# A change to a kernel

A Trainium2 kernel in raw Bass. Each change is traced through the code before it is run; then its result is given, and at the end why.

## The inputs

From the reference program:

~~~python
kernel_name = 'mk_gnn_preln_d2_gnn_r8_5f0a21'
~~~

The reference program's inputs, by name, type and shape:

~~~text
x: float32 [1250, 512]
src: int32 [20000]
dst: int32 [20000]
edge_type_2: int32 [20000]
node_vec1: float32 [1250, 1]
L0_gnn_f_w1: float32 [64, 16]
L0_gnn_f_b1: float32 [16]
L0_gnn_f_w2: float32 [16, 16]
L0_gnn_f_b2: float32 [16]
L0_gnn_s1_w: float32 [4, 16, 512]
L0_gnn_s1_b: float32 [4, 512]
L0_gnn_b1_w: float32 [4, 16, 512]
L0_gnn_b1_b: float32 [4, 512]
L0_gnn_wq: float32 [4, 512, 512]
L0_gnn_bq: float32 [4, 512]
L0_gnn_wk: float32 [4, 512, 512]
L0_gnn_bk: float32 [4, 512]
L0_gnn_wv: float32 [4, 512, 512]
L0_gnn_bv: float32 [4, 512]
L0_gnn_wo: float32 [4, 512, 512]
L0_gnn_bo: float32 [4, 512]
L0_gnn_s2_w: float32 [4, 16, 512]
L0_gnn_s2_b: float32 [4, 512]
L0_gnn_b2_w: float32 [4, 16, 512]
L0_gnn_b2_b: float32 [4, 512]
L0_gnn_m_w1: float32 [4, 512, 512]
L0_gnn_m_b1: float32 [4, 512]
L0_gnn_m_w2: float32 [4, 512, 512]
L0_gnn_m_b2: float32 [4, 512]
L1_gnn_basis1: float32 [30, 512, 512]
L1_gnn_att1: float32 [2, 30]
L1_gnn_gate_w1: float32 [2, 512, 1]
L1_gnn_root1: float32 [512, 512]
L1_gnn_bias1: float32 [512]
L1_gnn_basis2: float32 [30, 512, 512]
L1_gnn_att2: float32 [2, 30]
L1_gnn_gate_w2: float32 [2, 512, 1]
L1_gnn_root2: float32 [512, 512]
L1_gnn_bias2: float32 [512]
~~~

## The kernel

This version passes the check below. Parts that the changes do not touch are left out, as marked.

~~~python
import math
import concourse.bass as bass
from concourse import mybir
from contextlib import ExitStack
def gnn_kernel(nc, x_in, src, dst, edge_type, noise,
               f_w1, f_b1, f_w2, f_b2, s1_w, s1_b, b1_w, b1_b, wq, bq, wk, bk, wv, bv, wo, bo,
               s2_w, s2_b, b2_w, b2_b, m_w1, m_b1, m_w2, m_b2,
               basis1, att1, gate_w1, root1, bias1, basis2, att2, gate_w2, root2, bias2, out,
               edge_table, x_lat, score_bias, adj, rel_w, h_rgcn):
    fp32, f32r, bf16, f16 = mybir.dt.float32, mybir.dt.float32r, mybir.dt.bfloat16, mybir.dt.float16
    i32, i16 = mybir.dt.int32, mybir.dt.int16
    ALU, ACT, AX = mybir.AluOpType, mybir.ActivationFunctionType, mybir.AxisListType
    N, D = x_in.shape
    E = src.shape[0]
    T = 125
    NT = N // T
    W = 2 * T
    NP = N // W
    LAYERS = wq.shape[0]
    C = f_w2.shape[0]
    F2 = f_w1.shape[0]
    H = D // 128
    SW = 1254
    SB = SW // 3
# ... lines 25 to 29 left out
    EC = -(-E // 128)
    NB = 2 * NT
    GE = 256
    NG = (EC * 128 + NB * (GE - 1)) // GE
    TC = NG * GE // 128
    R, B = att1.shape
    QL = 8
    Q = D // 4
    ctx = ExitStack()
    with ctx:
# ... lines 40 to 65 left out
        class Map:
            def __init__(self, at):
                self.at = at
            def __call__(self, name, shape, dt=fp32):
                size = 2 if dt in (bf16, f16, i16) else 4
                for n in shape[1:]:
                    size *= n
                t = nc.alloc_sbuf_tensor_at(name, shape, dt, offset=self.at)
                self.at += (size + 31) // 32 * 32
                assert self.at <= END, (name, self.at, END)
                return t
# ... lines 77 to 82 left out
        SCRATCH0 = m.at
        cond3 = m("cond3", [96, N], f32r)
        SCRATCH = m.at
        TOP = END // 64 * 64 - 5 * 4 * D * 2
# ... lines 87 to 91 left out
        AHEAD = TOP - 2 * 4 * 4 * D - 3 * 4 * 2 * D
# ... lines 93 to 142 left out
        yr = [m(f"yr{i}", [T, 2, D]) for i in range(2)]
        rT_hi = [m(f"rT_hi{i}", [128, 4, W], f32r) for i in range(2)]
        rT_lo = [m(f"rT_lo{i}", [128, 4, W], f32r) for i in range(2)]
        m = Map(RG)
        adj16 = [m(f"adj16{i}", [T, NB, T], i16) for i in range(2)]
        adj_hi = [m(f"adj_hi{i}", [T, NB, T], f32r) for i in range(2)]
        adj_lo = m("adj_lo", [T, NB, T], f32r)
        res = [m(f"res{i}", [T, D]) for i in range(2)]
        xres = [m(f"xres{i}", [T, D]) for i in range(2)]
        m = Map(BASE)
        src_i, dst_i, typ_i = m("src_i", [128, EC], i32), m("dst_i", [128, EC], i32), m("typ_i", [128, EC], i32)
        dst_f, typ_f, tile_f = m("dst_f", [128, EC]), m("typ_f", [128, EC]), m("tile_f", [128, EC])
        bucket = m("bucket", [128, EC])
        bucket_id = m("bucket_id", [128, NB])
        mask = m("mask", [128, NB, EC], bf16)
        lower = m("lower", [128, 128], bf16)
# ... lines 159 to 165 stand in the diff
        pos_hi = m("pos_hi", [128, EC])
        row_i = m("row_i", [128, EC], i32)
        payload = m("payload", [128, EC, 2])
        empty = m("empty", [128, TC * 2])
        group_no = m("group_no", [1, NG])
        group_ge = m("group_ge", [1, NG, NB])
# ... lines 172 to 175 left out
        fw1 = m("fw1", [F2, C])
        fw2 = m("fw2", [C, C])
        fb = m("fb", [C, 4])
        z1 = m("z1", [C, N])
        z2 = m("z2", [C, N])
        assert m.at <= SCRATCH0
        m = Map(SCRATCH)
        group_tile = m("group_tile", [1, NG], i32)
        table = m("table", [128, TC, 2])
        basis_t = [m(f"basis_t{i}", [4 * B, QL, D]) for i in range(3)]
        att_z = [m(f"att_z{l}", [4 * B, 15 + 128]) for l in range(2)]
        w_out = [m(f"w_out{i}", [128, D]) for i in range(2)]
# ... lines 188 to 204 stand in the diff
                self.sem = ctx.enter_context(nc.semaphore(name))
                self.setup, self.layer, self.unit = setup, layer, unit
        def value(s, where, i):
# ... lines 208 to 210 left out
        def wait(eng, s, where, i):
            eng.wait_ge(s.sem, value(s, where, i))
        pe_end = Signal("pe_end", 3, 3)
        act_end = Signal("act_end", 3, 3)
        dve_end = Signal("dve_end", 3, 3)
        pool_end = Signal("pool_end", 3, 3)
        ENDS = (pe_end, act_end, dve_end, pool_end)
        def phase_begins(eng, where, i):
            for s in ENDS:
                wait(eng, s, where, i)
        x_loaded = [Signal(f"x_loaded{i}", (4, 3)[i], (5, 3)[i], 16) for i in range(2)]
        var_ready = Signal("var_ready", 7, 10)
        rstd_ready = Signal("rstd_ready", 7, 10)
# ... lines 224 to 230 stand in the diff
        mod_ps = Signal("mod_ps", 0, 20)
        y_ready = Signal("y_ready", 0, 20)
        yT_ps = Signal("yT_ps", 0, 20)
# ... lines 234 to 273 left out
        x_stored = [Signal(f"x_stored{i}", (3, 2)[i], (3, 2)[i], 16) for i in range(2)]
# ... lines 275 to 284 left out
        basis_in = [plain(f"basis_in{i}") for i in range(3)]
        w_stored = [plain(f"w_stored{i}") for i in range(2)]
# ... lines 287 to 318 left out
        def bank_of(groups, s, i):
            return 4 + groups.index((s, i)) % 4
        def bank_free(eng, groups, s, i, lay):
            n = groups.index((s, i))
            if n >= 4:
                wait(eng, groups[n - 4][0], lay, groups[n - 4][1])
        RC = 2 * EC
        NRC = NB * EC // RC
# ... lines 327 to 332 stand in the diff
        def _(sp):
            def load_mods(where, index, pair):
                for t, (w, b) in zip(mod_raw, pair):
                    sp.dma_start(t[0:C, :], w[bass.ds(index, 1), :, :].rearrange("a p d -> (a p) d"))\
                        .then_inc(mod_raw_in.sem, 16)
                    sp.dma_start(t[C:C + 1, :], b[bass.ds(index, 1), :]).then_inc(mod_raw_in.sem, 16)
            def load_w(where, index, w, n):
# ... lines 340 to 342 left out
                sp.dma_start(w_raw[:], w[bass.ds(index, 1), :, :].rearrange("a (c p) d -> p (a c) d", p=128))\
                    .then_inc(w_in.sem, 16)
            sp.wait_ge(edge_pads, 3)
            full = E // EC
            for t, a in ((src_i, src), (dst_i, dst), (typ_i, edge_type)):
                sp.dma_start(t[0:full, :], a[0:full * EC].rearrange("(p c) -> p c", c=EC)).then_inc(edges_in, 16)
                sp.dma_start(t[full:full + 1, 0:E - full * EC],
                             a[full * EC:E].rearrange("(p c) -> p c", p=1)).then_inc(edges_in, 16)
# ... lines 351 to 358 left out
            for l, a in enumerate((gate_w1, gate_w2)):
                r0 = 4 * LAYERS * H - 2 * R * 4 + R * 4 * l
                sp.dma_start(rows_all[r0:r0 + R * 4, :],
                             a.rearrange("r (c p) a -> (r c) (p a)", p=128)).then_inc(fw_in, 16)
            sp.wait_ge(att_zeroed, 2)
            for l, att in enumerate((att1, att2)):
                for r in range(R):
                    for ii in range(4):
                        col = 15 + 64 * r + 16 * ii
                        sp.dma_start(att_z[l][ii * B:(ii + 1) * B, col:col + 1],
# ... lines 369 to 375 stand in the diff
                rows = (basis1, basis2)[l].rearrange("b (i q) d -> i b q d", q=Q)
# ... lines 377 to 382 stand in the diff
            sp.dma_start(table[:].rearrange("p c k -> p (c k)"),
                         edge_table.rearrange("(p c) k -> p (c k)", c=TC)).then_inc(table_in, 16)
            for t in range(NT):
                sp.wait_ge(count_t_done, t + 1)
                if t == 0:
                    for p in range(2):
# ... lines 389 to 394 stand in the diff
            for i in range(2):
                sp.wait_ge(sbias_stored[i], 16 * NT // 2)
            with sp.Fori(0, LAYERS) as lay:
                def load_x(p):
                    sp.dma_start(x_slot[p % 2][:], pair_rows(x_lat, p)).then_inc(x_loaded[p % 2].sem, 16)
                phase_begins(sp, lay, -1)
                for p in range(2):
                    wait(sp, x_stored[p], lay, -1)
# ... lines 403 to 434 left out
                for p in range(NP):
                    wait(sp, x_done, lay, 2 * p + 1)
                    sp.dma_start(pair_rows(x_lat, p), x_slot[p % 2][:]).then_inc(x_stored[p % 2].sem, 16)
                    if p + 2 < NP:
                        wait(sp, x_stored[p % 2], lay, p // 2)
# ... lines 440 to 445 left out
            wait(sp, x_stored[0], "final", -1)
            wait(sp, x_stored[1], "final", -1)
            weights = [(rel_w[l, 0, :, :], rel_w[l, 1, :, :], root) for l, root in enumerate((root1, root2))]
            def load_r(l, n):
                if 3 * l + n:
                    sp.wait_ge(r_w_lo, 3 * l + n)
                sp.dma_start(w_rawr[:], weights[l][n].rearrange("(c p) d -> p c d", p=128)).then_inc(r_w_in, 16)
# ... lines 453 to 455 left out
            for l, bias in enumerate((bias1, bias2)):
# ... lines 457 to 489 left out
                for t in range(NT):
# ... lines 491 to 493 left out
                    sp.dma_start(adj16[t % 2][:], adj[t, :, :, :]).then_inc(r_adj_in[t % 2], 16)
                    if t >= 2:
                        store_result(t - 2)
                    if l:
                        sp.dma_start(xres[t % 2][:], x_lat[T * t:T * (t + 1), :]).then_inc(r_xres_in[t % 2], 16)
                    elif t in (1, 3, 5):
                        load_r(1, t // 2)
                store_result(NT - 2)
                store_result(NT - 1)
            for i in range(2):
                sp.wait_ge(r_out_stored[i], 16 * NT)
        @block.gpsimd
        def _(pool):
# ... lines 507 to 509 left out
            for l in range(2):
                pool.memset(att_z[l][:], 0.0).then_inc(att_zeroed, 1)
# ... lines 512 to 541 left out
            pool.drain().then_inc(pool_end.sem, 1)
            phase_begins(pool, "setup", 0)
            pool.drain().then_inc(pool_end.sem, 1)
# ... lines 545 to 547 left out
            pool.drain().then_inc(pool_end.sem, 1)
            with pool.Fori(0, LAYERS) as lay:
# ... lines 550 to 552 left out
                pool.drain().then_inc(pool_end.sem, 1)
# ... lines 554 to 559 left out
                pool.drain().then_inc(pool_end.sem, 1)
# ... lines 561 to 563 left out
                pool.drain().then_inc(pool_end.sem, 1)
# ... lines 565 to 568 left out
        def _(pe):
# ... lines 570 to 572 left out
            for c in range(NRC):
                if c >= 2:
                    pe.wait_ge(rank_out, c - 1)
                    pe.wait_ge(tot_out, c - 1)
                cols = mask_f[:, c * RC:(c + 1) * RC]
                pe.matmul(PS[:, c % 2, 0:RC], lower[:], cols, start=True, stop=True)
                pe.matmul(PS[:, 2 + c % 2, 0:RC], ones_b[:], cols, start=True, stop=True).then_inc(rank_ps, 1)
# ... lines 580 to 582 left out
            pe.wait_ge(sin_done, 1)
            for j, (c0, cn) in enumerate(CH):
                z = pe.matmul(PS[0:C, 4 + j, 0:cn], fw1[:], ph[:, c0:c0 + cn], start=True, stop=True)
# ... lines 586 to 607 stand in the diff
                pe.wait_ge(hot_ready, 2 * it + (b + 1))
                if not first:
                    pe.wait_ge(group_out, 2 * it + (b - 1))
                for h in range(2):
                    for j in range(3):
                        g = pe.matmul(PS[0:T, 3 * b + j, 0:SB], dst_hot[b][:, h, 0:T],
                                      src_hot[b][:, h, SB * j:SB * (j + 1)], start=(h == 0), stop=(h == 1))
                g.then_inc(count_ps, 1)
            for b in range(2):
                group_counts(0, b, True)
            with pe.Fori(1, NG // 2) as it:
                for b in range(2):
                    group_counts(it, b, False)
            pe.drain().then_inc(pe_end.sem, 1)
            phase_begins(pe, "setup", 1)
            for t in range(NT):
                pe.wait_ge(csum_ready, t + 1)
                if t >= 2:
                    pe.wait_ge(cnt1_ready, t - 1)
                for k in range(NT):
# ... lines 628 to 633 stand in the diff
                if i % 10:
                    wait(pe, y_ready, lay, i - 1)
                else:
# ... lines 637 to 673 left out
            with pe.Fori(0, LAYERS) as lay:
# ... lines 675 to 711 left out
                pe.drain().then_inc(pe_end.sem, 1)
# ... lines 713 to 755 left out
                pe.drain().then_inc(pe_end.sem, 1)
# ... lines 757 to 794 left out
                pe.drain().then_inc(pe_end.sem, 1)
            phase_begins(pe, "final", -1)
            counts_large = pe.value_load(large_flag[0:1, 0:1], min_val=0, max_val=1)
            for l in range(2):
# ... lines 799 to 844 left out
                pe.drain().then_inc(r_end[0], 1)
# ... lines 846 to 867 left out
                pe.drain().then_inc(r_end[0], 1)
        @block.scalar
        def _(act):
            def w_high(where, hi, n):
                wait(act, w_in, where, n - (0 if isinstance(where, str) else 2))
                act.activation(hi[:], w_raw[:], ACT.Copy).then_inc(w_hi_done.sem, 1)
            for p in range(NP):
                act.dma_start(x0[p][:], pair_rows(x_in, p)).then_inc(x_loaded[p % 2].sem, 16)
            for c in range(NRC):
                act.wait_ge(rank_ps, c + 1)
                act.activation(tot[:].rearrange("p k c -> p (k c)")[:, c * RC:(c + 1) * RC],
                               PS[:, 2 + c % 2, 0:RC], ACT.Copy).then_inc(tot_out, 1)
            act.wait_ge(phase_ready, 1)
            act.activation(ph[:], ph[:], ACT.Sin, scale=2.0 * math.pi).then_inc(sin_done, 1)
            act.wait_ge(z1_ps, 1)
# ... lines 883 to 917 stand in the diff
            phase_begins(act, "setup", 1)
            for t in range(NT):
                if t >= 2:
                    act.wait_ge(adj_stored[t % 2], 16 * (t // 2))
                act.activation(count_t[t % 2][:], count[:, :, T * t:T * (t + 1)], ACT.Copy).then_inc(count_t_done, 1)
                act.wait_ge(cnt1_ready, t + 1)
# ... lines 924 to 930 stand in the diff
                wait(act, yT_ps, lay, i)
                if before:
                    before()
                act.activation(dst_t[:, :, T * a:T * (a + 1)],
                               PS[:, 2 + a, 0:4 * T].rearrange("p (c t) -> p c t", c=4), ACT.Copy)\
                    .then_inc(yT_hi_done.sem, 1)
            with act.Fori(0, LAYERS) as lay:
                phase_begins(act, lay, -1)
# ... lines 939 to 942 left out
                for p in range(NP):
# ... lines 944 to 954 left out
                    for a in range(2):
# ... lines 956 to 960 left out
                        act.activation(v_hi[:, 2 * p + a, :], PS[0:T, bank_of(QKV_GROUPS, v_lo_done, 2 * p + a), :],
                                       ACT.Copy).then_inc(v_hi_done.sem, 1)
                    if p + 1 < NP:
                        yT_high(lay, 2 * p + 3, 1, yT_hi[(p + 1) % 2])
                act.drain().then_inc(act_end.sem, 1)
                phase_begins(act, lay, 0)
                def q_high(i):
# ... lines 968 to 970 left out
                    act.activation(q_hi[:, h, :], q_raw[:, h, W * p:W * (p + 1)], ACT.Copy).then_inc(q_hi_done.sem, 1)
# ... lines 972 to 1010 left out
                act.drain().then_inc(act_end.sem, 1)
# ... lines 1012 to 1041 left out
                act.drain().then_inc(act_end.sem, 1)
            phase_begins(act, "final", -1)
            for l in range(2):
# ... lines 1045 to 1056 left out
                def weights_high(l, n):
                    act.wait_ge(r_w_in, 16 * (3 * l + n + 1))
                    act.activation(wr_hi[n][:], w_rawr[:], ACT.Copy).then_inc(r_w_hi, 1)
# ... lines 1060 to 1065 left out
                for p in range(NP):
                    for a in range(2):
# ... lines 1068 to 1072 left out
                        for r in range(R):
                            act.wait_ge(r_mm_ps, 3 * i + r + 1)
                            act.activation(msg_hi[r][:, tile, :], PS[0:T, 4 + r, :], ACT.Copy,
                                           scale=gate_sb[0:T, 0, r:r + 1]).then_inc(r_m_hi, 1)
                        act.wait_ge(r_mm_ps, 3 * i + 3)
                        act.activation(self_term[:, tile, :], PS[0:T, 6, :], ACT.Copy).then_inc(r_self_out, 1)
                        if a == 0 and p + 1 < NP:
                            nodes_high(p + 1)
                act.drain().then_inc(r_end[1], 1)
                for e in (r_end[0], r_end[2]):
                    act.wait_ge(e, 2 * l + 1)
                for t in range(NT):
                    n = NT * l + t
                    act.wait_ge(r_adj_in[t % 2], 16 * (n // 2 + 1))
# ... lines 1087 to 1094 stand in the diff
            links = {"setup": 0, "layer": 0, "final": 0}
            def link(ins, where):
                kind = where if isinstance(where, str) else "layer"
                ins.then_inc(chain.sem, 1)
                wait(v, chain, where, links[kind])
                links[kind] += 1
            def norm_stats(where, i, x):
                s = i % 2
                for a in range(2):
                    last = v.bn_stats(bn[0:T, a, :], x[:, a, :])
                link(last, where)
                v.memset(wait_slot[0:1, 0:1], 0.0)
                for a in range(2):
                    last = v.bn_aggr(mv[0:T, s, 2 * a:2 * a + 2], bn[0:T, a, :])
                link(last, where)
                v.tensor_scalar(var_eps[0:T, s, :], mv[0:T, s, 1:4:2], EPS, None, ALU.add).then_inc(var_ready.sem, 1)
            def norm_apply(where, i, x, y):
                s = i % 2
                wait(v, rstd_ready, where, i)
                for a in range(2):
                    last = v.tensor_scalar(y[:, a, :], x[:, a, :], mv[0:T, s, 2 * a:2 * a + 1], rstd[0:T, s, a:a + 1],
                                           ALU.subtract, ALU.mult)
                last.then_inc(x_used.sem, 1)
# ... lines 1118 to 1126 left out
            link(v.tensor_copy(typ_f[:], typ_i[:]), "setup")
            link(v.tensor_scalar(tile_f[:], dst_f[:], 1.0 / T, 0.5 / T - 0.5, ALU.mult, ALU.add), "setup")
            link(v.tensor_scalar(tile_f[:], tile_f[:], MAGIC, None, ALU.add), "setup")
            link(v.tensor_scalar(tile_f[:], tile_f[:], MAGIC, None, ALU.subtract), "setup")
            v.scalar_tensor_tensor(payload[:, :, 1], tile_f[:], -float(T), dst_f[:], ALU.mult, ALU.add)
            link(v.tensor_scalar(typ_f[:], typ_f[:], 0.0, float(NT), ALU.not_equal, ALU.mult), "setup")
            link(v.tensor_tensor(bucket[:], typ_f[:], tile_f[:], ALU.add), "setup")
            v.tensor_tensor(mask[:], bucket[:].unsqueeze(1).to_broadcast([128, NB, EC]),
                            bucket_id[:].unsqueeze(2).to_broadcast([128, NB, EC]), ALU.is_equal).then_inc(mask_ready, 1)
# ... lines 1136 to 1138 left out
            link(v.tensor_copy(freq_off[:, 0:1], freq_i[:].bitcast(i32)), "setup")
            link(v.tensor_scalar(freq_off[:, 1:2], freq_off[:, 0:1], F2 / 2 - 0.5, 0.25, ALU.is_gt, ALU.mult), "setup")
            link(v.scalar_tensor_tensor(freq_off[:, 0:1], freq_off[:, 1:2], -2.0 * F2, freq_off[:, 0:1],
                                        ALU.mult, ALU.add), "setup")
            link(v.tensor_scalar(freq_off[:, 0:1], freq_off[:, 0:1], 1.0, 1.0 / 16, ALU.add, ALU.mult), "setup")
            link(v.tensor_scalar(ph[:], ph[:], freq_off[:, 0:1], freq_off[:, 1:2], ALU.mult, ALU.add), "setup")
            link(v.tensor_scalar(ph_int[:], ph[:], MAGIC, None, ALU.add), "setup")
            link(v.tensor_scalar(ph_int[:], ph_int[:], MAGIC, None, ALU.subtract), "setup")
            link(v.tensor_tensor(ph[:], ph[:], ph_int[:], ALU.subtract), "setup")
# ... lines 1148 to 1169 stand in the diff
            v.tensor_scalar(large_flag[:], large[:], 4096.0 / GE, None, ALU.is_gt)
            g_t, n, step = grp, 0, 1
            while step < NB:
                b_t = gpre[n % 2]
                v.tensor_tensor(b_t[:, step:], g_t[:, step:], g_t[:, 0:NB - step], ALU.add)
# ... lines 1175 to 1188 stand in the diff
            link(v.tensor_scalar(pos_hi[:], pos_hi[:], MAGIC, None, ALU.add), "setup")
# ... lines 1190 to 1195 stand in the diff
            for j, (c0, cn) in enumerate(CH):
                last = v.scalar_tensor_tensor(z1[:, c0:c0 + cn], PS[0:C, 4 + j, 0:cn], fb[:, 0:1], z2[:, c0:c0 + cn],
                                              ALU.add, ALU.mult)
            last.then_inc(silu_done, 1)
# ... lines 1200 to 1208 left out
            for j, (c0, cn) in enumerate(CH):
                v.tensor_scalar(cond3[0:C, c0:c0 + cn], PS[0:C, 4 + j, 0:cn], fb[:, 1:2], None, ALU.add)
                last = v.tensor_scalar(cond3[64:64 + C, c0:c0 + cn], PS[0:C, 4 + j, 0:cn], fb[:, 1:2], None, ALU.add)
            link(last, "setup")
            for j, (c0, cn) in enumerate(CH):
                last = v.scalar_tensor_tensor(cond3[32:32 + C, c0:c0 + cn], PS[0:C, 4 + j, 0:cn], fb[:, 1:2],
                                              cond3[0:C, c0:c0 + cn].bitcast(fp32), ALU.add, ALU.subtract)
            last.then_inc(cond_ready, 1)
            v.memset(count[:].bitcast(fp32), 0.0).then_inc(count_added, 1)
            v.drain().then_inc(dve_end.sem, 1)
# ... lines 1219 to 1221 left out
            def one_hot(it, b, first):
                if not first:
                    v.wait_ge(count_ps, 2 * it + (b - 1))
                for h in range(2):
# ... lines 1226 to 1228 left out
                    last = v.tensor_scalar(src_hot[b][:, h, :], node_no[:],
                                           table[:, bass.ds(4 * it + (2 * b + h), 1), 0:1].rearrange("p a k -> p (a k)"),
                                           None, ALU.is_equal)
                last.then_inc(hot_ready, 1)
            def add_group(it, b):
                k = v.value_load(group_tile[0:1, bass.ds(2 * it + b, 1)], min_val=0, max_val=NB - 1)
                tile = count[:, bass.ds(k, 1), :].rearrange("p a s -> p (a s)")
                v.wait_ge(group_out, 2 * it + (b + 1))
                v.wait_ge(count_added, 2 * it + (b + 1))
                v.tensor_tensor(tile, tile, count_add[b][:], ALU.add).then_inc(count_added, 1)
# ... lines 1239 to 1246 left out
            v.drain().then_inc(dve_end.sem, 1)
            def split_mods(lay, ph, mod=mod3, raw=mod_raw):
                wait(v, mod_raw_in, lay, ph)
                for b in range(2):
                    v.tensor_copy(mod[b][32:32 + C, :], raw[b][0:C, :])
                    last = v.tensor_copy(mod[b][0:C + 1, :], raw[b][:])
                link(last, lay)
                for b in range(2):
                    last = v.tensor_tensor(mod[b][64:64 + C + 1, :], raw[b][:], mod[b][0:C + 1, :].bitcast(fp32), ALU.subtract)
                last.then_inc(mod_ready.sem, 1)
            def w_low(where, lo, hi, n):
                wait(v, w_hi_done, where, n - (0 if isinstance(where, str) else 1))
                v.tensor_tensor(lo[:], w_raw[:], hi[:].bitcast(fp32), ALU.subtract).then_inc(w_lo_done.sem, 1)
# ... lines 1260 to 1262 left out
            def add_log(t):
                v.wait_ge(ln_done, t + 1)
                v.scalar_tensor_tensor(cnt0[t % 2][:, 0:N], cnt1[t % 2][:, 0:N], 1.0 / SCALE, cnt0[t % 2][:, 0:N],
                                       ALU.mult, ALU.add).then_inc(sbias_ready, 1)
            def both_relations(t):
# ... lines 1268 to 1270 left out
                v.tensor_tensor(csum[t % 2][:], count[:, 0:NT, n], count[:, NT:NB, n], ALU.add).then_inc(csum_ready, 1)
            both_relations(0)
            for t in range(NT):
# ... lines 1274 to 1280 left out
                for ps, c0, c1 in ((PS[0:T, k0:k0 + 2, 0:4 * T], 0, 8 * T), (PS[0:T, k0 + 2, 0:2 * T], 8 * T, N)):
# ... lines 1282 to 1284 left out
                    last = v.tensor_scalar(part(cnt1[t % 2]), ps, 1.0, None, ALU.max)
                last.then_inc(cnt1_ready, 1)
# ... lines 1287 to 1298 left out
            v.drain().then_inc(dve_end.sem, 1)
# ... lines 1300 to 1303 left out
            def modulate(lay, i, a, y):
                wait(v, mod_ps, lay, i)
                link(v.scalar_tensor_tensor(y[:, a, :], PS[0:T, 0, :], 1.0, y[:, a, :], ALU.add, ALU.mult), lay)
                v.tensor_tensor(y[:, a, :], PS[0:T, 1, :], y[:, a, :], ALU.add).then_inc(y_ready.sem, 1)
            def yT_low(lay, i, a, hi, lo):
                wait(v, yT_hi_done, lay, i)
                n = slice(T * a, T * (a + 1))
                v.tensor_tensor(lo[:, :, n], PS[:, 2 + a, 0:4 * T].rearrange("p (c t) -> p c t", c=4),
                                hi[:, :, n].bitcast(fp32), ALU.subtract).then_inc(yT_lo_done.sem, 1)
            with v.Fori(0, LAYERS) as lay:
# ... lines 1314 to 1316 left out
                for b, col in enumerate((bk_col, bq_col, b1_col)):
                    last = v.tensor_copy(col[:], cols_all[:, b, bass.ds(H * lay, H)])
                last.then_inc(cols_ready.sem, 1)
# ... lines 1320 to 1327 left out
                for p in range(NP):
# ... lines 1329 to 1348 left out
                    for a in range(2):
                        wait(v, v_hi_done, lay, 2 * p + a)
                        v.tensor_tensor(v_lo[:, 2 * p + a, :], PS[0:T, bank_of(QKV_GROUPS, v_lo_done, 2 * p + a), :],
                                        v_hi[:, 2 * p + a, :].bitcast(fp32), ALU.subtract).then_inc(v_lo_done.sem, 1)
                    if p + 1 < NP:
                        yT_low(lay, 2 * p + 3, 1, yT_hi[nxt], yT_lo[nxt])
                v.drain().then_inc(dve_end.sem, 1)
                phase_begins(v, lay, 0)
                def q_low(i):
                    wait(v, q_hi_done, lay, i)
                    p, h = divmod(i, 4)
                    v.tensor_tensor(q_lo[:, h, :], q_raw[:, h, W * p:W * (p + 1)], q_hi[:, h, :].bitcast(fp32),
                                    ALU.subtract).then_inc(q_lo_done.sem, 1)
                def masking(i, a):
# ... lines 1363 to 1370 left out
                    v.tensor_tensor_reduce(prob[u % 3][:].rearrange("p (j s) -> p j s", j=3), PS[0:T, 0:3, 0:SB],
                                           sbias[p % 2][a][:].rearrange("p (j s) -> p j s", j=3),
                                           1.0, -3e38, ALU.add, ALU.max, row_max[0:T, s]).then_inc(masked.sem, 1)
                    wait(v, masked, lay, u)
                    v.tensor_scalar(has_edge[0:T, s], row_max[0:T, s], 0.5 * NONE, None, ALU.is_gt)
                    v.tensor_scalar(neg_max[0:T, s], row_max[0:T, s], -SCALE, None, ALU.mult).then_inc(negmax_ready.sem, 1)
                def inverse(i, a):
# ... lines 1378 to 1381 left out
                    v.tensor_tensor(inv_den[0:T, s], inv_den[0:T, s], has_edge[0:T, s], ALU.mult).then_inc(inv_ready.sem, 1)
                def pT_low(i, a):
# ... lines 1384 to 1389 left out
                    v.tensor_tensor(pT_lo[i % 2][:, 8:10, n], PS[0:T, 5, 0:2 * T].rearrange("p (c t) -> p c t", c=2),
                                    pT_hi[i % 2][:, 8:10, n].bitcast(fp32), ALU.subtract).then_inc(pT_lo_done.sem, 1)
# ... lines 1392 to 1405 left out
                v.drain().then_inc(dve_end.sem, 1)
                phase_begins(v, lay, 1)
                def o_low(p):
                    wait(v, oT_hi_done, lay, p)
                    v.tensor_tensor(oT_lo[p % 2][:], q_raw[:, :, W * p:W * (p + 1)], oT_hi[p % 2][:].bitcast(fp32),
                                    ALU.subtract).then_inc(oT_lo_done.sem, 1)
                def add_attention(p):
                    x = x_slot[p % 2]
                    wait(v, x_loaded[p % 2], lay, (2, 1)[p % 2] + p // 2)
                    for a in range(2):
                        wait(v, wo_ps, lay, 2 * p + a)
                        v.tensor_tensor(x[:, a, :], PS[0:T, bank_of(MLP_GROUPS, x_added, 2 * p + a), :], x[:, a, :],
                                        ALU.add).then_inc(x_added.sem, 1)
# ... lines 1419 to 1434 left out
                for p in range(NP):
# ... lines 1436 to 1445 left out
                    for a in range(2):
                        wait(v, w2_ps, lay, 2 * p + a)
                        x = x_slot[p % 2]
                        v.tensor_tensor(x[:, a, :], PS[0:T, bank_of(MLP_GROUPS, x_done, 2 * p + a), :], x[:, a, :],
                                        ALU.add).then_inc(x_done.sem, 1)
# ... lines 1451 to 1463 left out
                v.drain().then_inc(dve_end.sem, 1)
            phase_begins(v, "final", -1)
            for l in range(2):
# ... lines 1467 to 1469 left out
                def weights_low(l, n):
                    v.wait_ge(r_w_hi, 3 * l + n + 1)
                    v.tensor_tensor(wr_lo[n][:], w_rawr[:], wr_hi[n][:].bitcast(fp32), ALU.subtract).then_inc(r_w_lo, 1)
                def normalise(p):
                    x, y = xr[p % 2], yr[p % 2]
                    v.wait_ge(r_x_in[p % 2], 32 * (p // 2 + 1))
                    v.tensor_tensor(x[:], x[:], lr[p % 2][:], ALU.add).then_inc(r_x1_ready, 1)
# ... lines 1477 to 1482 left out
                def nodes_low(p):
                    n = NP * l + p
                    for a in range(2):
                        v.wait_ge(r_hT_hi, 2 * n + a + 1)
                        c = slice(T * a, T * (a + 1))
                        v.tensor_tensor(rT_lo[n % 2][:, :, c], PS[:, a, 0:4 * T].rearrange("p (c t) -> p c t", c=4),
                                        rT_hi[n % 2][:, :, c].bitcast(fp32), ALU.subtract).then_inc(r_hT_lo, 1)
# ... lines 1490 to 1501 left out
                for p in range(NP):
                    if l == 0 and p + 1 < NP:
                        normalise(p + 1)
                    for a in range(2):
# ... lines 1506 to 1513 left out
                        v.tensor_tensor(g, PS[0:T, 3, 0:R], g, ALU.add).then_inc(r_gate_exp, 1)
# ... lines 1515 to 1525 left out
                v.drain().then_inc(r_end[2], 1)
                v.wait_ge(r_end[0], 2 * l + 1)
                v.wait_ge(r_end[1], 2 * l + 1)
                def adj_low(t):
# ... lines 1530 to 1533 left out
                    v.tensor_tensor(adj_lo[:], adj16[t % 2][:], adj_hi[t % 2][:].bitcast(fp32), ALU.subtract)\
                        .then_inc(r_adj_lo, 1)
                adj_low(0)
                for t in range(NT):
# ... lines 1538 to 1540 left out
                    v.wait_ge(r_agg_ps, n + 1)
                    if t >= 2:
                        v.wait_ge(r_out_stored[t % 2], 16 * (n // 2))
# ... lines 1544 to 1551 stand in the diff
                v.drain().then_inc(r_end[2], 1)
            assert (links["setup"], links["layer"]) == (chain.setup, chain.layer), links
_INS = ['x', 'src', 'dst', 'edge_type_2', 'node_vec1',
# ... lines 1555 to 1561 left out
_SCRATCH = [("edge_table", (25088, 2)), ("x_lat", (1250, 512)), ("score_bias", (10, 125, 1254)),
            ("adj", (10, 125, 20, 125), "int16"), ("rel_w", (2, 2, 512, 512)),
# ... lines 1564 to 1584 left out
~~~

## The check

Each version is built for the chip and then run in the instruction-level simulator with its race detector on. The run must end, and the outputs must be finite and agree with the reference within bounds. A version can fail by a data race, a semaphore race, a deadlock, NaN or inf, wrong values, a read of memory that it has not written, or a refusal by the build. The simulator fills memory that was never written with NaN and refuses most reads of bytes that still belong to an earlier tile.

## Change 1, to the kernel above

~~~diff
--- before.py
+++ after.py
@@ -159,7 +159,8 @@
         ones_b = m("ones_b", [128, 128], bf16)
         rank = m("rank", [128, NB, EC])
         tot = m("tot", [128, NB, EC])
-        pre = [m(f"pre{i}", [128, NB, EC]) for i in range(2)]
+        upto = m("upto", [128, NB, EC])
+        begin = m("begin", [128, NB])
         grp = m("grp", [128, NB])
         gpre = [m(f"gpre{i}", [128, NB]) for i in range(2)]
         pos = m("pos", [128, EC])
@@ -188,17 +189,18 @@
         x0 = [m(f"x0{i}", [T, 2, D]) for i in range(NP)]
         m = Map(BASE)
         count = m("count", [T, NB, SW], i16)
+        COUNT_END = m.at
         count_add = [m(f"count_add{i}", [T, SW], i16) for i in range(2)]
         node_no = m("node_no", [128, SW], f16)
         src_hot = [m(f"src_hot{i}", [128, 2, SW], bf16) for i in range(2)]
         dst_hot = [m(f"dst_hot{i}", [128, 2, 128], bf16) for i in range(2)]
         assert m.at <= SCRATCH0
-        m = Map(SCRATCH)
+        m = Map(COUNT_END)
         csum = [m(f"csum{i}", [T, NT, T]) for i in range(2)]
         cnt1 = [m(f"cnt1{i}", [T, SW]) for i in range(2)]
         cnt0 = [m(f"cnt0{i}", [T, SW]) for i in range(2)]
         count_t = [m(f"count_t{i}", [T, NB, T], i16) for i in range(2)]
-        assert m.at <= AHEAD
+        assert m.at <= SCRATCH0
         PS = ctx.enter_context(nc.psum_tensor("PS", [128, 8, 512], fp32))
         class Signal:
             def __init__(self, name, setup=0, layer=0, unit=1):
@@ -224,7 +226,7 @@
         x_used = Signal("x_used", 7, 10)
         MLP_NORM = (3, 4, 6, 8, 9)
         NEXT_NORM = (5, 7)
-        chain = Signal("chain", 62, 89)
+        chain = Signal("chain", 56, 89)
         const_ready = Signal("const_ready")
         mod_raw_in = Signal("mod_raw_in", 1, 2, 64)
         mod_ready = Signal("mod_ready", 1, 2)
@@ -327,6 +329,7 @@
         CH = ((0, 418), (418, 416), (834, 416))
         NW = 2 * (Q // 16)
         NL = 2 * (Q // QL)
+        NLA = NL - 6
         def pair_rows(a, p):
             return a[W * p:W * (p + 1), :].rearrange("(a t) d -> t a d", t=T)
         @block.sync
@@ -369,7 +372,7 @@
                                      att[r, :].rearrange("(b a) -> b a", a=1)).then_inc(att_in, 16)
             sp.wait_ge(empty_ready, 1)
             sp.dma_start(edge_table.rearrange("(p c) k -> p (c k)", c=TC), empty[:]).then_inc(table_filled, 16)
-            for n in range(NL):
+            def load_bases(n):
                 l, q0 = divmod(n * QL, Q)
                 if n >= 3:
                     sp.wait_ge(basis_used, n - 2)
@@ -377,6 +380,8 @@
                 for ii in range(4):
                     sp.dma_start(basis_t[n % 3][ii * B:(ii + 1) * B, :, :], rows[ii, :, q0:q0 + QL, :])\
                         .then_inc(basis_in[n % 3], 16)
+            for n in range(NLA + 3):
+                load_bases(n)
             load_mods("setup", 0, ((s1_w, s1_b), (b1_w, b1_b)))
             load_w("setup", 0, wk, 0)
             sp.wait_ge(scattered, 16 * EC)
@@ -389,6 +394,8 @@
                         wait(sp, x_stored[p], "setup", (3, 2)[p] - 1)
                         sp.dma_start(x_slot[p][:], pair_rows(x_lat, p)).then_inc(x_loaded[p].sem, 16)
                 sp.dma_start(adj[t, :, :, :], count_t[t % 2][:]).then_inc(adj_stored[t % 2], 16)
+                if NLA + 3 + t < NL:
+                    load_bases(NLA + 3 + t)
                 sp.wait_ge(sbias_ready, t + 1)
                 sp.dma_start(score_bias[t, :, :], cnt0[t % 2][:]).then_inc(sbias_stored[t % 2], 16)
             load_w("setup", 0, wq, 1)
@@ -586,22 +593,23 @@
             z.then_inc(z1_ps, 1)
             pe.wait_ge(att_in, 16 * 2 * R * 4)
             pe.wait_ge(rank_out, NRC)
-            for n in range(NW):
-                if n == 4:
+            def relation_weights(load, bank):
+                n = load // 2
+                if load % 2 == 0 and n >= 2:
+                    pe.wait_ge(basis_out, n - 1)
+                pe.wait_ge(basis_in[load % 3], 64 * (load // 3 + 1))
+                for q in range(QL):
+                    row = QL * (load % 2) + q
+                    g = pe.matmul(PS[:, bank, :], att_z[n // (NW // 2)][:, 15 - row:143 - row],
+                                  basis_t[load % 3][:, q, :], start=(row == 0), stop=(row == 15))
+                g.then_inc(basis_used, 1)
+            for load in range(NLA):
+                if load == 8:
                     pe.wait_ge(silu_done, 1)
                     for j, (c0, cn) in enumerate(CH):
                         z = pe.matmul(PS[0:C, 4 + j, 0:cn], fw2[:], z1[:, c0:c0 + cn], start=True, stop=True)
                     z.then_inc(z2_ps, 1)
-                if n >= 2:
-                    pe.wait_ge(basis_out, n - 1)
-                for half in range(2):
-                    load = 2 * n + half
-                    pe.wait_ge(basis_in[load % 3], 64 * (load // 3 + 1))
-                    for q in range(QL):
-                        row = QL * half + q
-                        g = pe.matmul(PS[:, n % 2, :], att_z[n // (NW // 2)][:, 15 - row:143 - row],
-                                      basis_t[load % 3][:, q, :], start=(row == 0), stop=(row == 15))
-                    g.then_inc(basis_used, 1)
+                relation_weights(load, load // 2 % 2)
             pe.drain().then_inc(pe_end.sem, 1)
             phase_begins(pe, "setup", 0)
             def group_counts(it, b, first):
@@ -628,6 +636,8 @@
                     g = pe.transpose(PS[0:T, 3 * (t % 2) + k // 4, T * (k % 4):T * (k % 4 + 1)],
                                      csum[t % 2][:, k, :], ident[0:T, 0:T])
                 g.then_inc(csumT_ps, 1)
+                if NLA + t < NL:
+                    relation_weights(NLA + t, 6 + (NLA + t) // 2 % 2)
             pe.drain().then_inc(pe_end.sem, 1)
             def mods(lay, ph, p, a, mod):
                 i = NP * 2 * ph + 2 * p + a
@@ -883,35 +893,22 @@
             for j, (c0, cn) in enumerate(CH):
                 z = act.activation(z2[:, c0:c0 + cn], PS[0:C, 4 + j, 0:cn], ACT.Exp, bias=fb[:, 2:3], scale=-1.0)
             z.then_inc(z1_exp, 1)
-            for n in range(NW):
+            def store_weights(n, bank):
                 l, q0 = divmod(16 * n, Q)
+                act.wait_ge(basis_used, 2 * n + 2)
+                if n >= 2:
+                    act.wait_ge(w_stored[n % 2], 32 * (n // 2))
+                act.activation(w_out[n % 2][:], PS[:, bank, :], ACT.Copy).then_inc(basis_out, 1)
+                act.wait_ge(basis_out, n + 1)
+                for r in range(R):
+                    act.dma_start(rel_w[l, r, :, :].rearrange("(i q) d -> i q d", q=Q)[:, q0:q0 + 16, :],
+                                  w_out[n % 2][64 * r:64 * (r + 1), :]).then_inc(w_stored[n % 2], 16)
+            for n in range(NLA // 2):
                 if n == 8:
                     for p in range(NP):
                         act.wait_ge(h0_ready, p + 1)
                         act.dma_start(pair_rows(x_lat, p), x0[p][:]).then_inc(x_stored[p % 2].sem, 16)
-                act.wait_ge(basis_used, 2 * n + 2)
-                if n >= 2:
-                    act.wait_ge(w_stored[n % 2], 32 * (n // 2))
-                act.activation(w_out[n % 2][:], PS[:, n % 2, :], ACT.Copy).then_inc(basis_out, 1)
-                act.wait_ge(basis_out, n + 1)
-                for r in range(R):
-                    act.dma_start(rel_w[l, r, :, :].rearrange("(i q) d -> i q d", q=Q)[:, q0:q0 + 16, :],
-                                  w_out[n % 2][64 * r:64 * (r + 1), :]).then_inc(w_stored[n % 2], 16)
-            act.drain().then_inc(act_end.sem, 1)
-            phase_begins(act, "setup", 0)
-            def group_to_int(it, b, first):
-                act.wait_ge(count_ps, 2 * it + (b + 1))
-                if not first:
-                    act.wait_ge(count_added, 2 * it + b)
-                act.activation(count_add[b][:].rearrange("p (j s) -> p j s", j=3), PS[0:T, 3 * b:3 * b + 3, 0:SB], ACT.Copy)\
-                    .then_inc(group_out, 1)
-            for b in range(2):
-                group_to_int(0, b, True)
-            with act.Fori(1, NG // 2) as it:
-                for b in range(2):
-                    group_to_int(it, b, False)
-            for i in range(2):
-                act.wait_ge(w_stored[i], 16 * NW)
+                store_weights(n, n % 2)
             wait(act, x_stored[0], "setup", (NP + 1) // 2 - 1)
             wait(act, x_stored[1], "setup", NP // 2 - 1)
             act.drain().then_inc(act_end.sem, 1)
@@ -924,7 +921,11 @@
                 act.activation(cnt1[t % 2][:, 0:N], cnt1[t % 2][:, 0:N], ACT.Ln).then_inc(ln_done, 1)
                 if t == 3:
                     w_high("setup", wk_hi, 0)
+                if t % 2 == 0 and t and NLA + t <= NL:
+                    n = (NLA + t) // 2 - 1
+                    store_weights(n, 6 + n % 2)
             for i in range(2):
+                act.wait_ge(w_stored[i], 16 * NW)
                 act.wait_ge(adj_stored[i], 16 * NT // 2)
             act.drain().then_inc(act_end.sem, 1)
             def yT_high(lay, i, a, dst_t, before=None):
@@ -1087,8 +1088,8 @@
                     if t >= 2:
                         act.wait_ge(r_agg_ps, n - 1)
                     act.activation(adj_hi[t % 2][:], adj16[t % 2][:], ACT.Copy).then_inc(r_adj_hi, 1)
-                    if l == 0 and t in (2, 4, 6):
-                        weights_high(1, t // 2 - 1)
+                    if l == 0 and t in (4, 6, 8):
+                        weights_high(1, t // 2 - 2)
                 act.drain().then_inc(r_end[1], 1)
         @block.vector
         def _(v):
@@ -1148,22 +1149,18 @@
             v.tensor_scalar(fb[:, 2:3], fb[:, 0:1], -1.0, None, ALU.mult)
             v.tensor_scalar(ph[:], ph[:], 0.4999999, -0.4999999, ALU.min, ALU.max).then_inc(phase_ready, 1)
             for c in range(NRC):
-                v.wait_ge(rank_ps, c + 1)
-                last = v.tensor_copy(rank[:].rearrange("p k c -> p (k c)")[:, c * RC:(c + 1) * RC], PS[:, c % 2, 0:RC])
-                last.then_inc(rank_out, 1)
+                v.wait_ge(tot_out, c + 1)
+                v.tensor_tensor(rank[:].rearrange("p k c -> p (k c)")[:, c * RC:(c + 1) * RC], PS[:, c % 2, 0:RC],
+                                tot[:].rearrange("p k c -> p (k c)")[:, c * RC:(c + 1) * RC], ALU.subtract)\
+                    .then_inc(rank_out, 1)
             v.wait_ge(tot_out, NRC)
             v.wait_ge(rank_out, NRC)
-            a_t, n = tot, 0
-            step = 1
-            while step < EC:
-                b_t = pre[n % 2]
-                v.tensor_tensor(b_t[:, :, step:], a_t[:, :, step:], a_t[:, :, 0:EC - step], ALU.add)
-                link(v.tensor_copy(b_t[:, :, 0:step], a_t[:, :, 0:step]), "setup")
-                a_t, n, step = b_t, n + 1, 2 * step
-            incl = a_t
-            other = pre[n % 2]
-            link(v.tensor_tensor(other[:], incl[:], tot[:], ALU.subtract), "setup")
-            link(v.tensor_scalar(grp[:], incl[:, :, EC - 1], GE - 1.0, 1.0 / GE, ALU.add, ALU.mult), "setup")
+            tot_f = tot[:].rearrange("p k c -> p (k c)")
+            link(v.tensor_tensor_scan(upto[:].rearrange("p k c -> p (k c)"), tot_f, tot_f, 0.0, ALU.add, ALU.max), "setup")
+            v.memset(begin[:, 0:1], 0.0)
+            link(v.tensor_copy(begin[:, 1:NB], upto[:, 0:NB - 1, EC - 1]), "setup")
+            link(v.tensor_tensor(grp[:], upto[:, :, EC - 1], begin[:], ALU.subtract), "setup")
+            link(v.tensor_scalar(grp[:], grp[:], GE - 1.0, 1.0 / GE, ALU.add, ALU.mult), "setup")
             link(v.tensor_scalar(grp[:], grp[:], 0.5 / GE - 0.5, MAGIC, ALU.add, ALU.add), "setup")
             link(v.tensor_scalar(grp[:], grp[:], MAGIC, None, ALU.subtract), "setup")
             link(v.tensor_reduce(large[:], grp[0:1, :], AX.X, ALU.max), "setup")
@@ -1175,14 +1172,10 @@
                 link(v.tensor_copy(b_t[:, 0:step], g_t[:, 0:step]), "setup")
                 g_t, n, step = b_t, n + 1, 2 * step
             ends = g_t
-            link(v.tensor_tensor(group_ge[:], group_no[:].unsqueeze(2).to_broadcast([1, NG, NB]),
-                                 ends[0:1, :].unsqueeze(1).to_broadcast([1, NG, NB]), ALU.is_ge), "setup")
-            link(v.tensor_reduce(group_no[:], group_ge[:], AX.X, ALU.add), "setup")
-            v.tensor_scalar(group_tile[:], group_no[:], NB - 1.0, None, ALU.min)
             link(v.tensor_tensor(grp[:], ends[:], grp[:], ALU.subtract), "setup")
-            link(v.tensor_scalar(grp[:], grp[:], float(GE), None, ALU.mult), "setup")
-            link(v.tensor_tensor(rank[:], rank[:], other[:], ALU.add), "setup")
-            link(v.tensor_tensor(rank[:], rank[:], grp[:].unsqueeze(2).to_broadcast([128, NB, EC]), ALU.add), "setup")
+            link(v.scalar_tensor_tensor(begin[:], grp[:], float(GE), begin[:], ALU.mult, ALU.subtract), "setup")
+            link(v.tensor_tensor(rank[:], rank[:], upto[:], ALU.add), "setup")
+            link(v.tensor_tensor(rank[:], rank[:], begin[:].unsqueeze(2).to_broadcast([128, NB, EC]), ALU.add), "setup")
             link(v.tensor_tensor(rank[:], rank[:], mask[:], ALU.mult), "setup")
             link(v.tensor_reduce(pos[:], rank[:].rearrange("p k c -> p c k"), AX.X, ALU.add), "setup")
             link(v.tensor_scalar(pos_hi[:], pos[:], 1.0 / 128, 1.0 / 256 - 0.5, ALU.mult, ALU.add), "setup")
@@ -1190,6 +1183,10 @@
             link(v.tensor_scalar(pos_hi[:], pos_hi[:], MAGIC, -(128.0 * TC - 1), ALU.subtract, ALU.mult), "setup")
             link(v.scalar_tensor_tensor(pos[:], pos[:], float(TC), pos_hi[:], ALU.mult, ALU.add), "setup")
             v.tensor_copy(row_i[:], pos[:]).then_inc(rows_ready, 1)
+            link(v.tensor_tensor(group_ge[:], group_no[:].unsqueeze(2).to_broadcast([1, NG, NB]),
+                                 ends[0:1, :].unsqueeze(1).to_broadcast([1, NG, NB]), ALU.is_ge), "setup")
+            link(v.tensor_reduce(group_no[:], group_ge[:], AX.X, ALU.add), "setup")
+            v.tensor_scalar(group_tile[:], group_no[:], NB - 1.0, None, ALU.min)
             v.wait_ge(z1_exp, 1)
             link(v.tensor_scalar(z2[:], z2[:], 1.0, None, ALU.add), "setup")
             link(v.reciprocal(z2[:], z2[:]), "setup")
@@ -1544,8 +1541,8 @@
                     link(v.tensor_tensor(res[t % 2][:], PS[0:T, t % 2, :], self_term[:, t, :], ALU.add), "final")
                     if l == 0:
                         v.tensor_scalar(res[t % 2][:], res[t % 2][:], 0.0, None, ALU.max).then_inc(r_res_ready, 1)
-                        if t in (2, 4, 6):
-                            weights_low(1, t // 2 - 1)
+                        if t in (4, 6, 8):
+                            weights_low(1, t // 2 - 2)
                     else:
                         v.wait_ge(r_xres_in[t % 2], 16 * (t // 2 + 1))
                         v.tensor_tensor(res[t % 2][:], res[t % 2][:], xres[t % 2][:], ALU.add).then_inc(r_res_ready, 1)
~~~

### Trace

1. The hunks in order.
   - Maps: `pre` (two buffers) becomes `upto` and `begin`.
   - Maps: `csum`, `cnt1`, `cnt0`, `count_t` move from SCRATCH to `COUNT_END`.
   - `chain` setup count 62 -> 56. New `NLA = NL - 6`.
   - SP: `load_bases`, with the last loads inside the count_t loop.
   - PE: `relation_weights`, banks 0/1 early and 6/7 late; `basis_used`, `basis_in`, `basis_out`.
   - ACT: `store_weights`. The weight loop shortens; `group_to_int`, one `act_end` increment and one `phase_begins` are deleted; the `w_stored` wait moves.
   - ACT/DVE final phase: `weights_high`/`weights_low` at t = 4, 6, 8.
   - DVE: rank copy becomes a subtract of `tot`; a scan replaces the doubling loop; `group_ge` and `group_tile` move after `rows_ready`.

2. Shapes. N=1250, D=512, T=125, NT=10, NB=20. `edge_table` has 25088 rows, so TC=196 and NG=98, which fits EC=157. Q=128, so NL=32, NW=16, NLA=26.

3. Is there space below SCRATCH0? `count` is 50160, rounded to 50176. Each of the eight moved buffers takes 5024, in all 40192. The sum is BASE + 90368. The setup map before the change holds four 12576-byte tables, mask 6304, z1/z2 10048, `group_ge` 7840 and smaller ones. The printed ones come to about 85 KB, and lines 172-175 are left out, as is the definition of `ph`/`ph_int`. The exact bound cannot be formed from printed lines. No refusal is shown.

4. Does `chain` count right? Removed: 8 doubling links (steps 1 to 128 below 157), the `other` link and the `grp` link, 10 in all. Added there: scan, begin copy, grp subtract, grp scale, 4. Later two links (`group_ge`, `group_no`) move and two are replaced by two. 62 - 6 = 56, matching the constant and the closing assert.

5. Scan values: state = max(tot + state, tot). Counts are non-negative, so this is a running sum over the flattened (bucket, column) axis. `begin[k]` is the end of bucket k-1, and `grp` is the difference, the bucket size. Position = (rank - tot) + upto + GE*start - begin, which equals the earlier exclusive prefix plus group start. `begin[:,0:1]` is memset before the linked copy. The scan is a Vector op on two SBUF inputs from the same tensor, same start quadrant. The values hold.

6. Rank PSUM: DVE now waits `tot_out >= c+1`, and ACT incremented that only after `rank_ps >= c+1`, which PE attaches to the second matmul. The Trainium skill (TensorE: Matmul & The Clock Gate) states that matmuls complete in program order, so bank c%2 is final. PE at c=2 waits both outputs >= 1. Closed by those waits.

7. Basis pipeline. SP loads 0..28 early; load 28 waits `basis_used >= 26`, which PE's 26 early loads reach. Load 26 uses slot 2 and waits `basis_in[2] >= 64*9 = 576`; loads 2,5,...,26 are nine. In the later loop load 29 waits for 27, made by PE at t=0 after the csum transposes, with no wait on SP's load 29. Load 31 comes at t=2 and is used by PE at t=5. Banks are 6 + 13%2 = 7, then 6, 7; transposes use 0..5. ACT stores n=13, 14, 15 at t=2, 4, 6: NLA+6 = 32 <= NL. Total `w_stored[i]` = 8*32 = 256 = 16*NW. These agree by count.

8. Removed ACT block. Is the work in it done elsewhere? The deleted lines are the whole of `def group_to_int(it, b, first)`, its two loops, `act.wait_ge(count_ps, ...)`, and
`act.activation(count_add[b]..., PS[0:T, 3 * b:3 * b + 3, 0:SB], ACT.Copy).then_inc(group_out, 1)`.
The new side of that hunk runs: weight loop with `store_weights(n, n % 2)`, two `x_stored` waits, `act.drain().then_inc(act_end.sem, 1)`. The next unchanged line is `phase_begins(act, "setup", 1)`. The hunk header says 35 lines become 22, and counting the new side gives 22, so nothing is hidden within it. No other hunk adds an increment of `group_out` or a write of `count_add`.

9. Who still waits on `group_out`? PE with it=1, b=0: `pe.wait_ge(group_out, 2 * it + (b - 1))`, that is 1. DVE in `add_group(it, b)`: `v.wait_ge(group_out, 2 * it + (b + 1))`, that is 1 at it=0, b=0. The old ACT loops made 2 + 97 trips for it=1..48, two each: 98 increments for NG=98, which is exactly the need, so no unchanged line made any. With it gone, `group_out` stays 0. DVE never passes its first addition, and PE never passes group 2. `one_hot` stalls with them.

10. Phase counts by hand. `act_end = Signal("act_end", 3, 3)`. Before: a drain after the weights, one after the groups, one after count_t, giving 3. Now the middle one is missing. `phase_begins(act, "setup", 1)` needs the second end of every engine, ACT's own included; ACT has raised it once. ACT therefore waits on itself, independently of step 9. PE and DVE do not reach their second end either, and SP waits `count_t_done >= 1`, which ACT raises only after that point.

11. Could something fail before the hang? Early ACT reads of banks 0/1 are fenced from the group matmuls by `phase_begins(pe, "setup", 0)`, which needs `act_end` 1, raised after the drain. Loads 26..28 land in `basis_t`, which shares SCRATCH with `table` and `group_tile` at separate offsets of one map. The moved `csum`/`cnt` buffers are never touched. `count_add` would be read unwritten, but the read sits behind the blocked `group_out` wait. No race is seen before the stop.

12. The final-phase shift to t = 4, 6, 8 keeps ACT and DVE using the same n: 0, 1, 2. It is not reached.

13. Forecast: the missing ACT group stage is certain on every schedule. The setup phase stops with DVE and PE waiting on `group_out` and ACT waiting on its own second `act_end`. The space sum is the lesser open point. A deadlock is the first failure expected.

Verdict before the run: it deadlocks (chance of passing: 2 in 100).

### Result

The version deadlocked.

~~~text
DeadlockException: Deadlock detected!
simulate(): machine quiescent with 17 timeline(s) still parked — deadlock:
  The program has branches, so an instruction said to be still to come may never run.
  Core 0: PE is stuck at I-1954 (Matmult, kernel.py:621): group_out (Sem197) is 0 and must be >= 1. Nothing found on this core adds to it.
  Core 0: DVE is stuck at I-9518 (EventSemaphore, just before kernel.py:1235): group_out (Sem197) is 0 and must be >= 1. Nothing found on this core adds to it.
  Core 0: ACT is stuck at I-8035 (EventSemaphore, just before kernel.py:919): pe_end (Sem100) is 1 and must be >= 2. PE I-1972 (Drain, just before kernel.py:636) would add 1, but comes 16 instructions after I-1954, where PE is stuck; 4 more instructions would add to it.
  Core 0: PL is stuck at I-1331 (EventSemaphore, just before kernel.py:538): pe_end (Sem100) is 1 and must be >
~~~

## Trying a fix

Steps 8 to 10 found this fault. The hunk around `store_weights` deleted `group_to_int`, the only adder to `group_out`: PE and DVE need 1 and read 0, and the ACT line waits for `pe_end` 2. Restoring that stage also restores the second `act_end`. Step 12 missed a later slip: SP's `load_r(1, 1)` at t = 3 waits `r_w_lo` 4, now raised at t = 4, behind `adj` 4.

~~~diff
--- before.py
+++ after.py
@@ -504,6 +504,6 @@
                     if l:
                         sp.dma_start(xres[t % 2][:], x_lat[T * t:T * (t + 1), :]).then_inc(r_xres_in[t % 2], 16)
-                    elif t in (1, 3, 5):
-                        load_r(1, t // 2)
+                    elif t in (3, 5, 7):
+                        load_r(1, t // 2 - 1)
                 store_result(NT - 2)
                 store_result(NT - 1)
@@ -910,4 +910,17 @@
                         act.dma_start(pair_rows(x_lat, p), x0[p][:]).then_inc(x_stored[p % 2].sem, 16)
                 store_weights(n, n % 2)
+            act.drain().then_inc(act_end.sem, 1)
+            phase_begins(act, "setup", 0)
+            def group_to_int(it, b, first):
+                act.wait_ge(count_ps, 2 * it + (b + 1))
+                if not first:
+                    act.wait_ge(count_added, 2 * it + b)
+                act.activation(count_add[b][:].rearrange("p (j s) -> p j s", j=3), PS[0:T, 3 * b:3 * b + 3, 0:SB], ACT.Copy)\
+                    .then_inc(group_out, 1)
+            for b in range(2):
+                group_to_int(0, b, True)
+            with act.Fori(1, NG // 2) as it:
+                for b in range(2):
+                    group_to_int(it, b, False)
             wait(act, x_stored[0], "setup", (NP + 1) // 2 - 1)
             wait(act, x_stored[1], "setup", NP // 2 - 1)
~~~

ACT again raises `group_out` 98 times and `act_end` three times, so the group stage and its phase gate can finish. The late `w_stored` wait stays where the change put it. SP's loads at t = 3, 5, 7 each precede their use at 4, 6, 8, and wait for `r_w_lo` 3, 4, 5, which are reached in time. The open risk is the moved `cnt0` below `SCRATCH0`: left-out layer writes may meet a `score_bias` store still in flight. Chance of passing: 80 in 100.

The patched version failed with a data race.

~~~text
RaceCondition: Single-core race (core 0)
WRITE(x_second_61) without proper synchronization with prior op READ(w_out1_185) that updates w_stored1 to 176, but this WRITE only waited on w_stored1 >= 160. Both are SDMA packets (numbered per (queue, engine) ring, over the whole run, in the order their producers registered them): prior is packets on HWDGE queue of Activation (qActDynamicHW) engines 0,1,2,3 (#32 on engine 0); current is packets on HWDGE queue of SP (qSPDynamicHW) engines 0,1,2,3,4 (#156 on engine 0): different DMA queues, and nothing but a waited semaphore orders packets across queues. Remedy: wait the earlier DMA's semapho [cut]
[cut]
~~~

### A second try, on top of the first

The first patch's faults are gone: ACT and SP run on. A memory fault they hid now shows. SP loads `x_slot[1]`, likely `x_second`, in the count_t loop at t = 0, over `w_out1`. The step from 160 to 176 is the first DMA of store n = 11: five odd stores of 32 precede it, and ACT waited only for 160. The change moved ACT's `w_stored` wait behind that loop, and store 13 would use `w_out1` while x lives there, so a wait alone is too little. One repair is to have stores 0 to 12 finished, 224 and 192, before ACT's second end, and other buffers for 13 to 15. After `count_t` there is likely room. `basis_t` and `att_z`, also live late, move to the start of SCRATCH, away from the overlap.

~~~diff
--- before.py
+++ after.py
@@ -182,8 +182,8 @@
         assert m.at <= SCRATCH0
         m = Map(SCRATCH)
+        basis_t = [m(f"basis_t{i}", [4 * B, QL, D]) for i in range(3)]
+        att_z = [m(f"att_z{l}", [4 * B, 15 + 128]) for l in range(2)]
         group_tile = m("group_tile", [1, NG], i32)
         table = m("table", [128, TC, 2])
-        basis_t = [m(f"basis_t{i}", [4 * B, QL, D]) for i in range(3)]
-        att_z = [m(f"att_z{l}", [4 * B, 15 + 128]) for l in range(2)]
         w_out = [m(f"w_out{i}", [128, D]) for i in range(2)]
         x0 = [m(f"x0{i}", [T, 2, D]) for i in range(NP)]
@@ -201,4 +201,5 @@
         cnt0 = [m(f"cnt0{i}", [T, SW]) for i in range(2)]
         count_t = [m(f"count_t{i}", [T, NB, T], i16) for i in range(2)]
+        w_late = [m(f"w_late{i}", [128, D]) for i in range(2)]
         assert m.at <= SCRATCH0
         PS = ctx.enter_context(nc.psum_tensor("PS", [128, 8, 512], fp32))
@@ -899,9 +900,10 @@
                 if n >= 2:
                     act.wait_ge(w_stored[n % 2], 32 * (n // 2))
-                act.activation(w_out[n % 2][:], PS[:, bank, :], ACT.Copy).then_inc(basis_out, 1)
+                w_buf = (w_out if n < NLA // 2 else w_late)[n % 2]
+                act.activation(w_buf[:], PS[:, bank, :], ACT.Copy).then_inc(basis_out, 1)
                 act.wait_ge(basis_out, n + 1)
                 for r in range(R):
                     act.dma_start(rel_w[l, r, :, :].rearrange("(i q) d -> i q d", q=Q)[:, q0:q0 + 16, :],
-                                  w_out[n % 2][64 * r:64 * (r + 1), :]).then_inc(w_stored[n % 2], 16)
+                                  w_buf[64 * r:64 * (r + 1), :]).then_inc(w_stored[n % 2], 16)
             for n in range(NLA // 2):
                 if n == 8:
@@ -923,4 +925,6 @@
                 for b in range(2):
                     group_to_int(it, b, False)
+            for i in range(2):
+                act.wait_ge(w_stored[i], 32 * ((NLA // 2 + 1 - i) // 2))
             wait(act, x_stored[0], "setup", (NP + 1) // 2 - 1)
             wait(act, x_stored[1], "setup", NP // 2 - 1)
~~~

Stores 0 to 12 finish before any engine enters the count_t phase, and stores 13 to 15 no longer touch `w_out`. The map below `SCRATCH0` grows to BASE + 94464; the earlier setup map, with `ph` and `ph_int` likely in it, came to about 95400, so it should fit narrowly. Other left-out buffers loaded early, such as `wk_hi`, may still lie over `basis_t`, and a `score_bias` store may still meet a layer write. These two weigh most. Chance of passing: 55 in 100.

The patched version passed the check.

The pass confirms that the program ends without a race and with right values; it was not run on a chip. The patch cures the faults: `group_out` has its adder, and late stores use `w_late`. It gives up only the overlap of stores 11 and 12 with the start of the count_t loop; the waits inside `store_weights` had already ended stores 0 to 10. Try 2's "The first patch's faults are gone" held only for the first deadlock: that run never showed the final-phase `load_r`. That `x_second` is `x_slot[1]` was also inferred: its allocation is left out, and the load at t = 0 is the one that fits the message. The room for `w_late` and the need to move `basis_t` were guessed from left-out lines; no run tested that move alone.

## Why change 1 failed

The deciding rule comes from the code: a wait whose increments do not exist never ends. Before the change `group_to_int` made 2 + 48*2 = 98 increments. A chip would hang too (not run). The Trainium skill (Debugging Trainium Hangs) lists unsatisfiable semaphore waits as a usual cause of a hang.

The same rule applies to a circle of waits. In the final phase SP at t = 3 would wait for an increment that DVE makes at t = 4, which needs `adj16` of t = 4, loaded by SP later. Before the change DVE made it at t = 2. This one is read from the code; no run reached it.

The race has its own rule: nothing orders packets across DMA queues but a waited semaphore, as the Trainium skill (DMA: Bandwidth & Descriptors) also says of a dependent DMA. Before the change ACT waited for `16 * NW` on both `w_stored` before its second setup end, so every store had left `w_out` before SP loaded `x_slot`.

The trace in hindsight. The forecast of a deadlock was right. Steps 8 and 9 decided it.

Step 9 is false in "2 + 97 trips for it=1..48": the loop makes 48 trips, 96 increments, and with the first 2 that gives 98.

Step 4 is false in "two are replaced by two": the `GE` scale and the two additions to `rank`, three linked lines, are replaced by three. The total of 56 stands.

Step 13 is false in "ACT waiting on its own second `act_end`": ACT stopped at `pe_end`, the first signal in `ENDS`. Step 10's "ACT therefore waits on itself" names a later obstacle, never reached.

Step 12 compared ACT with DVE and left out SP, whose `load_r` stayed at t = 1, 3, 5; by the code the final phase would have stopped there.

Step 7 agreed "by count", and its counts are right. But they say when a store ends, not what else lives on its bytes. The run after the first try showed `x_second` written while store 11 could still be reading `w_out1`. That store 13 would then write `w_out1` over that data follows from the code; the run stopped at the race.

Step 3 rested on left-out lines; the build's success settles that the asserts held, and the patched version's pass settles the same with `w_late` added.

To carry over. When a change rewrites a loop and deletes the code after it on one engine, list each semaphore the deleted lines raised, `group_out` and `act_end` here, and find for every remaining wait the line that still raises it. When work moves to a later phase, check also which buffers of that phase share its bytes, and which engine's loads must move with it.
